# A change to a kernel

A Trainium2 kernel in Tile for eight cores. Each change is traced through the code before it is run; then its result is given, and at the end why.

## The inputs

From the reference program:

~~~python
kernel_name = 'mk_seq_postln_d1_jaxref_r4_55e439'
~~~

The reference program's inputs, by name, type and shape, before any split over the cores:

~~~text
L0_attn_x: bfloat16 [2, 2048, 256]
L0_attn_Wq: bfloat16 [1024, 256]
L0_attn_Wk: bfloat16 [1024, 256]
L0_attn_Wv: bfloat16 [256, 256]
L0_attn_Wdl: bfloat16 [192, 256]
L0_attn_Wdt: bfloat16 [16, 256]
L0_attn_Wout: bfloat16 [256, 256]
L0_attn_A_log: bfloat16 [16]
L0_attn_dt_bias: bfloat16 [16]
L0_attn_Lp: bfloat16 [16, 12]
L0_attn_ln_g: bfloat16 [256]
L0_attn_ln_b: bfloat16 [256]
L0_ffn_wf: bfloat16 [256, 256]
L0_ffn_uf: bfloat16 [256, 256]
L0_ffn_bf: bfloat16 [256]
L0_ffn_wi: bfloat16 [256, 256]
L0_ffn_ui: bfloat16 [256, 256]
L0_ffn_bi: bfloat16 [256]
L0_ffn_wc: bfloat16 [256, 256]
L0_ffn_uc: bfloat16 [256, 256]
L0_ffn_bc: bfloat16 [256]
L0_ffn_wo: bfloat16 [256, 256]
L0_ffn_uo: bfloat16 [256, 256]
L0_ffn_bo: bfloat16 [256]
L0_ffn_in_c: bfloat16 [256]
~~~

## The kernel

This version passes the check below.

~~~python
import ml_dtypes
import numpy as np
import concourse.bass as bass
from concourse import mybir
from concourse.kernels.custom_comms.mesh import tile_mesh_allgather_device
from concourse.libnrt import PhysicalAddress, get_dma_mask_from_physical
from concourse.libnrt_rust import logical_to_physical_core_id
BF = mybir.dt.bfloat16
F32 = mybir.dt.float32
AF = mybir.ActivationFunctionType
ALU = mybir.AluOpType
GROUPS = [list(range(8))]
NODES = [32, 16, 8, 4, 2, 1]
KOFF = [0, 32, 48, 56, 60, 62]
def input_shard_spec():
    return {"L0_attn_x": (None, ("core_a", "core_b", "hbm"), None)}
def core_address(logical, arm):
    return PhysicalAddress.from_phys(logical_to_physical_core_id(logical, arm.node_id_4), node_id=arm.node_id_4)
def _const_table():
    tau = np.arange(128)
    ident = np.eye(128, dtype=np.float32)
    mr = np.zeros((128, 64), np.float32)
    ml = np.zeros((128, 64), np.float32)
    for l in range(1, 7):
        for t in range(128):
            k = KOFF[l - 1] + ((t % 64) >> l)
            if t & (1 << (l - 1)):
                mr[t, k] = 1.0
            else:
                ml[t, k] = 1.0
    id64 = (np.arange(64)[None, :] == (tau % 64)[:, None]).astype(np.float32)
    deltas = []
    for l in range(1, 8):
        half = 1 << (l - 1)
        d = np.zeros((128, 128), np.float32)
        for t in range(128):
            m = ((t >> l) << l) + half
            if t & half:
                d[m : t + 1, t] = 1.0
            else:
                d[t + 1 : m, t] = 1.0
        deltas.append(d)
    deltas.append((tau[:, None] <= tau[None, :]).astype(np.float32))
    deltas.append((tau[:, None] > tau[None, :]).astype(np.float32))
    deltas.append(np.ones((128, 128), np.float32))
    return np.concatenate([ident, mr, ml, id64] + deltas, axis=1).astype(ml_dtypes.bfloat16)
SOURCES = [[0, 2, 4, 6], [0, 1, 4, 5], [0, 1, 2, 3]]
def _rank_table():
    tab = np.zeros((8, 20), np.float32)
    for p in range(8):
        tab[p, 0:8] = np.arange(8) < p
        for l, srcs in enumerate(SOURCES):
            for j, r in enumerate(srcs):
                tab[p, 8 + 4 * l + j] = 0.0 if r < p and (r >> l) == (p >> l) ^ 1 else -30000.0
    return tab
def kernel(tc, ins, outs):
    nc = tc.nc
    out = outs[0]
    I = {k[3:]: v for k, v in ins.items()}
    pid = nc.sync.partition_id()
    ctab = nc.inline_tensor(_const_table(), name="ctab")
    rtab = nc.inline_tensor(_rank_table(), name="rtab")
    NCT = 128 + 64 * 3 + 1280
    with (
        tc.sbuf_pool(name="sb", bufs=1) as sb,
        tc.sbuf_pool(name="wk", bufs=2) as wk,
        tc.sbuf_pool(name="w4", bufs=4) as w4,
        tc.psum_pool(name="pa", bufs=4) as pap,
        tc.psum_pool(name="pb", bufs=4) as pbp,
    ):
        def pm():
            return pap.tile([128, 512], F32, name="ma", tag="a")
        def pf():
            return pbp.tile([128, 512], F32, name="mb", tag="b")
        def pta():
            return pap.tile([128, 1024], BF, name="ta", tag="a")
        def ptb():
            return pbp.tile([128, 1024], BF, name="tb", tag="b")
        x_nat = sb.tile([128, 4, 256], BF, name="x_nat")
        ct = sb.tile([128, NCT], BF, name="ct")
        xT = sb.tile([128, 2, 512], BF, name="xT")
        wdT = sb.tile([128, 2, 208], BF, name="wdT")
        wvT = sb.tile([128, 2, 256], BF, name="wvT")
        wkT = sb.tile([128, 2, 1024], BF, name="wkT")
        wqT = sb.tile([128, 2, 1024], BF, name="wqT")
        woT = sb.tile([128, 2, 256], BF, name="woT")
        fT = sb.tile([128, 8, 2, 256], BF, name="fT")
        wdt_n = sb.tile([16, 256], BF, name="wdt_n")
        wdl_n = sb.tile([96, 2, 256], BF, name="wdl_n")
        bc_small = sb.tile([128, 16 + 16 + 192], BF, name="bc_small")
        gb = sb.tile([128, 2, 256], BF, name="gb")
        rm = sb.tile([128, 20], F32, name="rm")
        suf = sb.tile([128, 8, 16], F32, name="suf")
        nc.vector.memzero(suf[:, 7, :])
        vec = sb.tile([8, 128], BF, name="vec")
        bo = sb.tile([128, 256], BF, name="bo")
        nc.gpsimd.memzero(bo[:])
        nc.scalar.dma_start(out=x_nat[:], in_=I["attn_x"][:, :, :].rearrange("b (c p) d -> p (b c) d", p=128))
        nc.scalar.dma_start(out=wdt_n[:], in_=I["attn_Wdt"][:, :])
        nc.scalar.dma_start(out=wdl_n[:], in_=I["attn_Wdl"][:, :].rearrange("(o p) d -> p o d", p=96))
        nc.sync.dma_start(out=ct[:, 0:128], in_=ctab[:, 0:128])
        nc.sync.dma_start_transpose(out=wkT[:], in_=I["attn_Wk"][:, :])
        nc.sync.dma_start_transpose(out=wvT[:], in_=I["attn_Wv"][:, :])
        nc.sync.dma_start_transpose(out=wqT[:], in_=I["attn_Wq"][:, :])
        nc.sync.dma_start(out=ct[:, 128:], in_=ctab[:, 128:])
        nc.sync.dma_start(out=rm[:], in_=rtab[bass.ds(pid, 1), :].squeeze(0).partition_broadcast(128))
        nc.scalar.dma_start(out=bc_small[:, 0:16], in_=I["attn_A_log"][:].partition_broadcast(128))
        nc.scalar.dma_start(out=bc_small[:, 16:32], in_=I["attn_dt_bias"][:].partition_broadcast(128))
        nc.scalar.dma_start(out=bc_small[:, 32:224], in_=I["attn_Lp"][:, :].flatten().partition_broadcast(128))
        for i, nm in enumerate(["ffn_bf", "ffn_bi", "ffn_bc", "ffn_in_c"]):
            nc.gpsimd.dma_start(out=vec[2 * i : 2 * i + 2, :], in_=I[nm][:].rearrange("(k p) -> k p", p=128))
        nc.gpsimd.dma_start(out=bo[0:1, :], in_=I["ffn_bo"][:].unsqueeze(0))
        nc.gpsimd.dma_start(out=gb[:, 0, :], in_=I["attn_ln_g"][:].partition_broadcast(128))
        nc.gpsimd.dma_start(out=gb[:, 1, :], in_=I["attn_ln_b"][:].partition_broadcast(128))
        ident = ct[:, 0:128]
        mr = ct[:, 128:192]
        ml = ct[:, 192:256]
        id64 = ct[:, 256:320]
        def delta(i):
            return ct[:, 320 + 128 * i : 448 + 128 * i]
        ones1 = sb.tile([128, 128], BF, name="ones1")
        nc.gpsimd.memset(ones1[:], 1.0)
        warm = sb.tile([128, 512], BF, name="warm")
        nc.vector.memzero(warm[:])
        pw = pm()
        for i in range(7):
            nc.tensor.matmul(pw[:], lhsT=warm[:, 0:128], rhs=warm[:], start=True, stop=True)
        mrx = sb.tile([128, 64, 16], BF, name="mrx")
        mlx = sb.tile([128, 64, 16], BF, name="mlx")
        nc.gpsimd.tensor_copy(out=mlx[:], in_=ml.unsqueeze(2).broadcast_to([128, 64, 16]))
        nc.gpsimd.tensor_copy(out=mrx[:], in_=mr.unsqueeze(2).broadcast_to([128, 64, 16]))
        s7 = sb.tile([128, 4, 8, 2, 16], BF, name="s7")
        s8 = sb.tile([128, 2, 8, 2, 16], BF, name="s8")
        sl = sb.tile([128, 2, 3, 8, 2, 16], BF, name="sl")
        nc.vector.memzero(s7[:])
        nc.vector.memzero(s8[:])
        nc.vector.memzero(sl[:])
        mhalf = sb.tile([128, 4], F32, name="mhalf")
        nc.vector.memset(mhalf[:], -0.5)
        xr = sb.tile([128, 2, 64, 16], BF, name="xr")
        xl = sb.tile([128, 2, 64, 16], BF, name="xl")
        xr1 = sb.tile([128, 16, 2, 64], BF, name="xr1")
        xl1 = sb.tile([128, 16, 2, 64], BF, name="xl1")
        for t in (xr, xl):
            nc.vector.memzero(t[:, :, 63, :])
        for t in (xr1, xl1):
            nc.vector.memset(t[:, :, :, 63], 0.0)
        w = sb.tile([128, 4, 2, 512], BF, name="w")
        y0 = sb.tile([128, 4, 256], BF, name="y0")
        y7 = sb.tile([128, 4, 256], BF, name="y7")
        y8 = sb.tile([128, 2, 256], BF, name="y8")
        y9 = sb.tile([128, 4, 3, 256], BF, name="y9")
        nc.vector.memzero(y7[0:64])
        def ord5(ap):
            return ap.rearrange("p t (c two b q) -> p t b two c q", b=2, two=2, c=2)
        def hv(ap):
            return ap.rearrange("p (q two d) -> p two q d", two=2, d=16)
        yas = [sb.tile([128, 2, 7, 256], BF, name="ya%d" % c) for c in range(2)]
        for c in range(2):
            nc.gpsimd.memzero(yas[c][:])
        zdt = sb.tile([128, 1, 64], F32, name="zdt")
        zl = sb.tile([128, 12, 64], F32, name="zl")
        dtp = sb.tile([128, 64], F32, name="dtp")
        sp = sb.tile([128, 12, 64], BF, name="sp")
        g = sb.tile([128, 64], F32, name="g")
        gs = sb.tile([128, 2, 64], BF, name="gs")
        e = sb.tile([128, 10, 64], BF, name="e")
        a = sb.tile([128, 8, 64], BF, name="a")
        send = sb.tile([128, 288], BF, name="send")
        xrT = sb.tile([128, 4, 8, 128], BF, name="xrT")
        xlT = sb.tile([128, 4, 8, 128], BF, name="xlT")
        ev, av = ord5(e[:]), ord5(a[:])
        def build(eng, dst, src, mk, c):
            for l in range(6):
                n, k0 = NODES[l], KOFF[l]
                eng.tensor_mul(
                    out=dst[:, :, k0 : k0 + n, :],
                    in0=src[:, l, c * 32 : c * 32 + 32].rearrange("p (two u) -> p two u", two=2).unsqueeze(2).broadcast_to([128, 2, n, 16]),
                    in1=mk[:, k0 : k0 + n, :].unsqueeze(1).broadcast_to([128, 2, n, 16]))
        def masks(c, b, src, dst, eng):
            t = ptb()
            for pr in range(8):
                nc.tensor.transpose(t[:, pr * 128 : pr * 128 + 128], src[:, :, :, b * 8 + pr].rearrange("p two k -> p (two k)"), ident)
            o = dst[:, 2 * b + c].rearrange("p a b -> p (a b)")
            if eng is nc.scalar:
                return nc.scalar.copy(out=o, in_=t[:])
            return eng.tensor_copy(out=o, in_=t[:])
        with tc.manual_schedule(engines={mybir.EngineType.PE, mybir.EngineType.Pool}):
            dg = sb.tile([128, 64, 64], BF, name="dg")
            qT = sb.tile([128, 8, 512], BF, name="qT")
            kT = sb.tile([128, 8, 512], BF, name="kT")
            kn = sb.tile([128, 4, 1024], BF, name="kn")
            v = sb.tile([128, 4, 256], BF, name="v")
            v9 = sb.tile([128, 4, 256], BF, name="v9")
            v8 = sb.tile([128, 2, 256], BF, name="v8")
            v7 = sb.tile([64, 4, 256], BF, name="v7")
            every = sb.tile([128, 8, 288], BF, name="every")
            av9 = sb.tile([128, 3, 4, 16], BF, name="av9")
            xb = sb.tile([128, 4, 256], F32, name="xb")
            def diag(c):
                nc.gpsimd.tensor_mul(
                    out=dg[:, c * 32 : c * 32 + 32, :],
                    in0=id64.unsqueeze(1).broadcast_to([128, 32, 64]),
                    in1=sp[:, 0, c * 32 : c * 32 + 32].unsqueeze(2).broadcast_to([128, 32, 64]))
            def vscale(eng, dst, bc, typ, ps=slice(0, 128)):
                n = ps.stop - ps.start
                eng.tensor_mul(out=hv(dst), in0=hv(v[ps, bc, :]), in1=ev[ps, typ, bc // 2, :, bc % 2].unsqueeze(3).broadcast_to([n, 2, 8, 16]))
            def ktp(pr):
                p = pm()
                for dk in range(2):
                    nc.tensor.matmul(p[:], lhsT=wkT[:, dk, pr * 128 : pr * 128 + 128], rhs=xT[:, dk, :], start=dk == 0, stop=dk == 1)
                if pr in (2, 3, 4, 5):
                    nc.vector.tensor_copy(out=kT[:, pr, :], in_=p[:])
                else:
                    nc.scalar.copy(out=kT[:, pr, :], in_=p[:])
            def qtp(pr):
                p = pm()
                for dk in range(2):
                    nc.tensor.matmul(p[:], lhsT=wqT[:, dk, pr * 128 : pr * 128 + 128], rhs=xT[:, dk, :], start=dk == 0, stop=dk == 1)
                nc.scalar.activation(out=qT[:, pr, :], in_=p[:], func=AF.Copy, scale=0.125)
            t = ptb()
            for dk in range(2):
                for bc in range(4):
                    nc.tensor.transpose(t[:, dk * 512 + bc * 128 : dk * 512 + bc * 128 + 128], x_nat[:, bc, dk * 128 : dk * 128 + 128], ident)
            nc.vector.tensor_copy(out=xT[:].rearrange("p a b -> p (a b)"), in_=t[:])
            t = ptb()
            for dk in range(2):
                nc.tensor.transpose(t[:, dk * 208 : dk * 208 + 16], wdt_n[:, dk * 128 : dk * 128 + 128], ident[0:16, 0:16])
                for o in range(2):
                    nc.tensor.transpose(t[:, dk * 208 + 16 + o * 96 : dk * 208 + 112 + o * 96], wdl_n[:, o, dk * 128 : dk * 128 + 128], ident[0:96, 0:96])
            nc.vector.tensor_copy(out=wdT[:].rearrange("p a b -> p (a b)"), in_=t[:, 0:416])
            aexp = sb.tile([128, 16], F32, name="aexp")
            nc.scalar.activation(out=aexp[:], in_=bc_small[:, 0:16], func=AF.Exp)
            junk = sb.tile([128, 2], F32, name="junk")
            nc.scalar.activation(out=junk[:, 0:1], in_=aexp[:, 0:1], func=AF.Softplus)
            aneg = sb.tile([128, 2, 2, 2, 8], F32, name="aneg")
            for b in range(2):
                nc.vector.tensor_scalar_mul(out=aneg[:, :, :, b, :], in0=aexp[:].rearrange("p (q two) -> p two q", two=2).unsqueeze(1).broadcast_to([128, 2, 2, 8]), scalar1=-1.0)
            zv = ord5(zl[:])
            zd = ord5(zdt[:])
            ps4 = []
            for bc in range(4):
                b, c = bc // 2, bc % 2
                p = pf()
                ps4.append(p)
                for dk in range(2):
                    nc.tensor.matmul(p[:, 0:208], lhsT=xT[:, dk, bc * 128 : bc * 128 + 128], rhs=wdT[:, dk, :], start=dk == 0, stop=dk == 1)
                nc.vector.tensor_add(out=zd[:, 0, b, :, c, :], in0=p[:, 0:16].rearrange("p (q two) -> p two q", two=2), in1=bc_small[:, 16:32].rearrange("p (q two) -> p two q", two=2))
            nc.scalar.activation(out=dtp[:], in_=zdt[:, 0, :], func=AF.Softplus)
            for bc in range(4):
                b, c = bc // 2, bc % 2
                nc.vector.tensor_mul(
                    out=zv[:, 0:12, b, :, c, :].rearrange("p l two q -> p two q l"),
                    in0=ps4[bc][:, 16:208].rearrange("p (q two l) -> p two q l", two=2, l=12),
                    in1=bc_small[:, 32:224].rearrange("p (q two l) -> p two q l", two=2, l=12))
            nc.vector.tensor_mul(out=g[:], in0=dtp[:], in1=aneg[:].rearrange("p c t b q -> p (c t b q)"))
            nc.vector.tensor_copy(out=gs[:, 0], in_=g[:])
            nc.vector.tensor_sub(out=gs[:, 1], in0=g[:], in1=gs[:, 0])
            nc.scalar.activation(out=sp[:].rearrange("p a b -> p (a b)"), in_=zl[:].rearrange("p a b -> p (a b)"), func=AF.Softplus)
            nc.scalar.activation(out=junk[:, 1:2], in_=sp[:, 11, 63:64], func=AF.Exp)
            diag(0)
            for pr in range(7):
                ktp(pr)
            pe0 = pf()
            pe1 = pf()
            for l in range(7):
                o = pe0[:, l * 64 : l * 64 + 64]
                for hl in range(2):
                    nc.tensor.matmul(o, lhsT=delta(l), rhs=gs[:, hl], start=hl == 0, stop=hl == 1)
            for c, dm in ((1, 7), (0, 8)):
                o = pe0[:, 448:512].rearrange("p (c r) -> p c r", c=2)[:, c]
                for hl in range(2):
                    nc.tensor.matmul(o, lhsT=delta(dm), rhs=gs[:, hl].rearrange("p (c r) -> p c r", c=2)[:, c], start=hl == 0, stop=hl == 1)
            for ti, dm, c_in, c_out in ((0, 7, 0, 1), (1, 8, 1, 0)):
                o = pe1[:, ti * 64 : ti * 64 + 64]
                for hl in range(2):
                    nc.tensor.matmul(o, lhsT=delta(dm), rhs=gs[:, hl], start=hl == 0, stop=False)
                o2 = o.rearrange("p (c r) -> p c r", c=2)[:, c_out]
                for hl in range(2):
                    nc.tensor.matmul(o2, lhsT=delta(9), rhs=gs[:, hl].rearrange("p (c r) -> p c r", c=2)[:, c_in], start=False, stop=hl == 1)
            o = pe1[:, 128:160]
            for c in range(2):
                for hl in range(2):
                    nc.tensor.matmul(o, lhsT=delta(9), rhs=gs[:, hl].rearrange("p (c r) -> p c r", c=2)[:, c], start=c == 0 and hl == 0, stop=c == 1 and hl == 1)
            nc.scalar.activation(out=e[:, 0:8, :].rearrange("p a b -> p (a b)"), in_=pe0[:], func=AF.Exp)
            nc.scalar.activation(out=e[:, 8:10, :].rearrange("p a b -> p (a b)"), in_=pe1[:, 0:128], func=AF.Exp)
            ktp(7)
            nc.vector.tensor_mul(out=a[:], in0=sp[:, 1:9, :], in1=e[:, 0:8, :])
            build(nc.vector, xl[:], e, mlx, 0)
            build(nc.vector, xr[:], a, mrx, 0)
            for bc in range(4):
                p = pm()
                for dk in range(2):
                    nc.tensor.matmul(p[:, 0:256], lhsT=xT[:, dk, bc * 128 : bc * 128 + 128], rhs=wvT[:, dk, :], start=dk == 0, stop=dk == 1)
                nc.scalar.copy(out=v[:, bc, :], in_=p[:, 0:256])
            for b in range(2):
                vscale(nc.gpsimd, v8[:, b, :], 2 * b, 7)
            for bc in range(4):
                vscale(nc.gpsimd, v7[:, bc, :], bc, 6, slice(0, 64))
            for bc in range(4):
                t = pta()
                for pr in range(8):
                    nc.tensor.transpose(t[:, pr * 128 : pr * 128 + 128], kT[:, pr, bc * 128 : bc * 128 + 128], ident)
                if bc % 2:
                    nc.vector.tensor_copy(out=kn[:, bc, :], in_=t[:])
                else:
                    nc.scalar.copy(out=kn[:, bc, :], in_=t[:])
            for bc in range(4):
                vscale(nc.vector, v9[:, bc, :], bc, 9)
            for h2 in range(2):
                ps = slice(64 * h2, 64 * h2 + 64)
                nc.vector.tensor_copy(out=send[ps, 256:272], in_=pe1[ps, 128 + 16 * h2 : 144 + 16 * h2])
                nc.vector.tensor_sub(out=send[ps, 272:288], in0=pe1[ps, 128 + 16 * h2 : 144 + 16 * h2], in1=send[ps, 256:272])
            for pr in range(4):
                qtp(pr)
            for b in range(2):
                masks(0, b, xl, xlT, nc.vector)
            p9 = pf()
            for b in range(2):
                for pr in range(8):
                    for c in range(2):
                        bc = 2 * b + c
                        nc.tensor.matmul(p9[:, b * 256 + pr * 32 : b * 256 + pr * 32 + 32], lhsT=kn[:, bc, pr * 128 : pr * 128 + 128], rhs=v9[:, bc, pr * 32 : pr * 32 + 32], start=c == 0, stop=c == 1)
            for h2 in range(2):
                ps = slice(64 * h2, 64 * h2 + 64)
                nc.vector.tensor_copy(out=send[ps, 0:256].rearrange("p (d q) -> p q d", d=16), in_=p9[ps, :].rearrange("p (q two d) -> p two q d", two=2, d=16)[:, h2])
            tile_mesh_allgather_device(tc, every[:], send[:], "R p f -> S p R f", replica_groups=GROUPS)
            nc.sync.dma_start_transpose(out=woT[:], in_=I["attn_Wout"][:, :])
            FW = [(0, "wf"), (4, "uf"), (1, "wi"), (5, "ui"), (2, "wc"), (6, "uc"), (3, "wo"), (7, "uo")]
            def late(src, dst, sc, mk, first, ws):
                for l in range(6):
                    n, k0 = NODES[l], KOFF[l]
                    (nc.vector if l < first else nc.gpsimd).tensor_mul(
                        out=src[:, :, :, k0 : k0 + n],
                        in0=sc[:, l, 32:64].rearrange("p (two u) -> p u two", two=2).unsqueeze(3).broadcast_to([128, 16, 2, n]),
                        in1=mk[:, k0 : k0 + n].unsqueeze(1).unsqueeze(1).broadcast_to([128, 16, 2, n]))
                for b in range(2):
                    nc.sync.dma_start_transpose(out=dst[:, 2 * b + 1], in_=src[:, b * 8 : b * 8 + 8].rearrange("p u two k -> p (u two k)"))
                for i, nm in ws:
                    nc.sync.dma_start_transpose(out=fT[:, i, :, :], in_=I["ffn_" + nm][:, :])
            late(xr1, xrT, a, mr, 1, FW[:1])
            late(xl1, xlT, e, ml, 0, FW[1:])
            diag(1)
            nc.gpsimd.tensor_add(out=xb[:], in0=x_nat[:], in1=gb[:, 1, :].unsqueeze(1).broadcast_to([128, 4, 256]))
            for b in range(2):
                masks(0, b, xr, xrT, nc.vector if b else nc.scalar)
            for pr in range(4, 8):
                qtp(pr)
            def tiles(bc, pool=False):
                b, c = bc // 2, bc % 2
                sco = [pm(), pm()]
                for pr in range(8):
                    for blk in range(2):
                        op = slice(64 * blk, 64 * blk + 64)
                        tk = slice(bc * 128 + blk * 64, bc * 128 + blk * 64 + 64)
                        for par in range(2):
                            rp = slice(64 * par, 64 * par + 64)
                            nc.tensor.matmul(sco[par][op, pr * 64 : pr * 64 + 64], lhsT=kT[rp, pr, tk], rhs=qT[rp, pr, tk], start=True, stop=True)
                sc = []
                for par in range(2):
                    sc.append(w4.tile([128, 512], BF, name="sc"))
                    nc.scalar.copy(out=sc[par][:], in_=sco[par][:])
                yield
                msk = [pm(), pm()]
                for pr in range(8):
                    for blk in range(2):
                        op = slice(64 * blk, 64 * blk + 64)
                        tb = slice(blk * 64, blk * 64 + 64)
                        for par in range(2):
                            rp = slice(64 * par, 64 * par + 64)
                            nc.tensor.matmul(msk[par][op, pr * 64 : pr * 64 + 64], lhsT=xlT[rp, bc, pr, tb], rhs=xrT[rp, bc, pr, tb], start=pr == 0, stop=False, skip_group_check=True)
                for par in range(2):
                    d0 = c * 32 + par * 16 + b * 8
                    nc.tensor.matmul(msk[par][:], lhsT=ident, rhs=dg[:, d0 : d0 + 8, :], start=False, stop=True, skip_group_check=True)
                yield
                nc.vector.tensor_mul(out=w[:, bc, 0, :], in0=msk[0][:], in1=sc[0][:])
                yield
                if pool:
                    mk = wk.tile([128, 512], BF, name="mk")
                    nc.scalar.copy(out=mk[:], in_=msk[1][:])
                    yield
                    nc.gpsimd.tensor_mul(out=w[:, bc, 1, :], in0=mk[:], in1=sc[1][:])
                else:
                    nc.vector.tensor_mul(out=w[:, bc, 1, :], in0=msk[1][:], in1=sc[1][:])
            def values(bc):
                pv = [pm(), pm()]
                for h in range(16):
                    for blk in range(2):
                        op = slice(64 * blk, 64 * blk + 64)
                        nc.tensor.matmul(pv[blk][op, h * 16 : h * 16 + 16], lhsT=w[op, bc, h % 2, (h // 2) * 64 : (h // 2) * 64 + 64], rhs=v[op, bc, h * 16 : h * 16 + 16], start=True, stop=True)
                for blk in range(2):
                    op = slice(64 * blk, 64 * blk + 64)
                    nc.scalar.copy(out=y0[op, bc, :], in_=pv[blk][op, 0:256])
            def level78(bc):
                q7 = pf()
                for pr in range(8):
                    nc.tensor.matmul(q7[64:128, pr * 32 : pr * 32 + 32], lhsT=qT[:, pr, bc * 128 + 64 : bc * 128 + 128], rhs=s7[:, bc, pr].rearrange("p a b -> p (a b)"), start=True, stop=True)
                nc.vector.tensor_mul(
                    out=hv(y7[64:128, bc, :]),
                    in0=hv(q7[64:128, 0:256]),
                    in1=av[64:128, 6, bc // 2, :, bc % 2].unsqueeze(3).broadcast_to([64, 2, 8, 16]))
                if bc % 2 == 1:
                    yield
                    b = bc // 2
                    q8 = pf()
                    for pr in range(8):
                        nc.tensor.matmul(q8[:, pr * 32 : pr * 32 + 32], lhsT=qT[:, pr, bc * 128 : bc * 128 + 128], rhs=s8[:, b, pr].rearrange("p a b -> p (a b)"), start=True, stop=True)
                    nc.vector.tensor_mul(
                        out=hv(y8[:, b, :]),
                        in0=hv(q8[:, 0:256]),
                        in1=av[:, 7, b, :, 1].unsqueeze(3).broadcast_to([128, 2, 8, 16]))
            x2 = sb.tile([128, 4, 256], BF, name="x2")
            x2T = sb.tile([128, 2, 512], BF, name="x2T")
            def stats(src, r):
                st = wk.tile([128, 6], F32, name="st")
                nc.vector.bn_stats(out=st[:], in_=src)
                yield
                mv = wk.tile([128, 2], F32, name="mv")
                nc.vector.bn_aggr(out=mv[:], in_=st[:])
                yield
                rs = wk.tile([128, 1], F32, name="rs")
                nc.vector.tensor_scalar_add(out=rs[:], in0=mv[:, 1:2], scalar1=1e-5)
                nc.gpsimd.tensor_tensor(out=rs[:], in0=rs[:], in1=mhalf[:, 0:1], op=ALU.pow)
                r[:] = [mv, rs]
            def finish(bc):
                b = bc // 2
                for hh in range(2):
                    p = pf()
                    pl = p[:, 0:384].rearrange("p (l q x) -> p l q x", l=3, q=4)
                    for pr in range(4):
                        nc.tensor.matmul(pl[:, :, pr, :], lhsT=qT[:, hh * 4 + pr, bc * 128 : bc * 128 + 128], rhs=sl[:, b, :, hh * 4 + pr].rearrange("p l a b -> p l (a b)"), start=True, stop=True)
                    nc.vector.tensor_mul(
                        out=y9[:, bc, :, hh * 128 : hh * 128 + 128].rearrange("p l (g d) -> p l g d", d=16),
                        in0=p[:, 0:384].rearrange("p (l g d) -> p l g d", l=3, d=16),
                        in1=av9[:, :, bc, hh * 8 : hh * 8 + 8].unsqueeze(3).broadcast_to([128, 3, 8, 16]))
                    yield
                srcs = [y0[:, bc], y7[:, bc]] + ([y8[:, b]] if bc % 2 else []) + [y9[:, bc, l] for l in range(3)]
                p = pf()
                for hf in range(2):
                    for i, s in enumerate(srcs):
                        nc.tensor.matmul(p[:, hf * 128 : hf * 128 + 128], lhsT=s[:, hf * 128 : hf * 128 + 128], rhs=ident, start=i == 0, stop=i == len(srcs) - 1)
                yT = wk.tile([128, 256], BF, name="yT")
                nc.scalar.copy(out=yT[:], in_=p[:, 0:256])
                yield
                po = pf()
                for hf in range(2):
                    nc.tensor.matmul(po[:, 0:256], lhsT=yT[:, hf * 128 : hf * 128 + 128], rhs=woT[:, hf, :], start=hf == 0, stop=False)
                nc.tensor.matmul(po[:, 0:256], lhsT=ident, rhs=x_nat[:, bc, :], start=False, stop=True)
                o = wk.tile([128, 256], F32, name="o")
                yield
                r = []
                yield from stats(po[:, 0:256], r)
                yield
                mv, rs = r
                nc.vector.scalar_tensor_tensor(out=o[:], in0=po[:, 0:256], scalar=mv[:, 0:1], in1=gb[:, 0, :], op0=ALU.subtract, op1=ALU.mult)
                yield
                nc.vector.scalar_tensor_tensor(out=o[:], in0=o[:], scalar=rs[:], in1=xb[:, bc, :], op0=ALU.mult, op1=ALU.add)
                yield
                yield from stats(o[:], r)
                yield
                mv, rs = r
                if bc % 2:
                    nc.vector.tensor_scalar(out=x2[:, bc, :], in0=o[:], scalar1=mv[:, 0:1], scalar2=rs[:], op0=ALU.subtract, op1=ALU.mult)
                else:
                    nm = wk.tile([128, 1], F32, name="nm")
                    nc.vector.scalar_tensor_tensor(out=nm[:], in0=mv[:, 0:1], scalar=-1.0, in1=rs[:], op0=ALU.mult, op1=ALU.mult)
                    nc.scalar.activation(out=x2[:, bc, :], in_=o[:], func=AF.Identity, scale=rs[:], bias=nm[:])
                yield
                t = ptb()
                for dk in range(2):
                    nc.tensor.transpose(t[:, dk * 128 : dk * 128 + 128], x2[:, bc, dk * 128 : dk * 128 + 128], ident)
                yield
                nc.scalar.activation(out=x2T[:, :, bc * 128 : bc * 128 + 128], in_=t[:, 0:256].rearrange("p (a b) -> p a b", a=2), func=AF.Copy)
            c1 = sb.tile([128, 2, 2, 128], BF, name="c1")
            c2 = sb.tile([128, 2, 2, 128], BF, name="c2")
            yo = sb.tile([128, 2, 2, 256], BF, name="yo")
            def ffn_step(c, step):
                tk = (2 * step + c) * 128
                pg = [pm(), pm()]
                bias = b6 if step else b60
                nc.tensor.matmul(pg[0][:], lhsT=ident, rhs=bias[:, 0:4].unsqueeze(2).broadcast_to([128, 4, 128]), start=True, stop=False, skip_group_check=True)
                nc.tensor.matmul(pg[1][:, 0:256], lhsT=ident, rhs=bias[:, 4:6].unsqueeze(2).broadcast_to([128, 2, 128]), start=True, stop=False, skip_group_check=True)
                def part(w0, rhs, last):
                    for q in range(3):
                        for mo in range(2):
                            c0 = (q % 2) * 256 + mo * 128
                            for k in range(2):
                                nc.tensor.matmul(pg[q // 2][:, c0 : c0 + 128], lhsT=fT[:, w0 + q, k, mo * 128 : mo * 128 + 128], rhs=rhs[:, k], start=False, stop=last and k == 1, skip_group_check=True)
                yield
                if step:
                    part(4, c1[:, c], False)
                    yield
                part(0, x2T[:, :, tk : tk + 128], True)
                yield
                fi = wk.tile([128, 2, 256], BF, name="fi")
                gg = wk.tile([128, 256], BF, name="gg")
                nc.scalar.activation(out=fi[:].rearrange("p a b -> p (a b)"), in_=pg[0][:], func=AF.Sigmoid)
                nc.scalar.activation(out=gg[:], in_=pg[1][:, 0:256], func=AF.Tanh)
                yield
                ig = wk.tile([128, 256], BF, name="ig")
                fc = wk.tile([128, 256], BF, name="fc")
                prev = c1[:, c] if step else c0b[:]
                nc.vector.tensor_mul(out=fc[:], in0=fi[:, 0, :], in1=prev.rearrange("p a b -> p (a b)"))
                yield
                nc.vector.tensor_mul(out=ig[:], in0=fi[:, 1, :], in1=gg[:])
                yield
                nc.vector.tensor_add(out=(c2 if step else c1)[:, c].rearrange("p a b -> p (a b)"), in0=ig[:], in1=fc[:])
            def ffn_out(c):
                os = [pf()[:, 0:256] for b in range(2)]
                for b in range(2):
                    bc = 2 * b + c
                    nc.tensor.matmul(os[b], lhsT=ones1[:], rhs=bo[:], start=True, stop=False)
                    for dk in range(2):
                        nc.tensor.matmul(os[b], lhsT=x2T[:, dk, bc * 128 : bc * 128 + 128], rhs=fT[:, 3, dk, :], start=False, stop=False)
                yield
                for b in range(2):
                    for mk in range(2):
                        nc.tensor.matmul(os[b], lhsT=c2[:, c, mk, :], rhs=fT[:, 7, mk, :], start=False, stop=mk == 1)
                yield
                hh = [wk.tile([128, 256], BF, name="hh") for b in range(2)]
                for b in range(2):
                    nc.scalar.activation(out=hh[b][:], in_=os[b], func=AF.Tanh)
                    yield
                r = [[], []]
                g = [stats(hh[b][:], r[b]) for b in range(2)]
                add = lambda b: nc.vector.tensor_add(out=hh[b][:], in0=hh[b][:], in1=x2[:, 2 * b + c, :])
                add(0)
                nx(g[0])
                add(1)
                nx(g[0])
                nx(g[0])
                nx(g[1])
                nx(g[1])
                nx(g[1])
                for b in range(2):
                    yield
                    mv, rs = r[b]
                    nc.vector.tensor_scalar(out=yo[:, c, b, :], in0=hh[b][:], scalar1=mv[:, 0:1], scalar2=rs[:], op0=ALU.subtract, op1=ALU.mult)
            ov = out[:, :, :].rearrange("b (r c p) d -> p r b c d", r=8, c=2, p=128)
            def store(c):
                ya = yas[c]
                for arm in tc.SwitchCoreId([mybir.EngineType.Pool, mybir.EngineType.SP]):
                    rank = arm.logical % 8
                    node = arm.logical - rank
                    root = core_address(node, arm)
                    if rank:
                        for b in range(2):
                            cc.remote_dma(
                                ya[:, b, rank - 1, :], yo[:, c, b, :], remote_sem=cc.sems[2 * c + b],
                                pid=root.pnc, routing_id=root.rid, dma_engine_mask=get_dma_mask_from_physical(arm.pa.phys, root.phys))
                    else:
                        n = sum(bin(get_dma_mask_from_physical(core_address(node + r, arm).phys, root.phys)).count("1") for r in range(1, 8))
                        cc.wait_entry_barrier(synchronizes=[ya[:]])
                        for b in range(2):
                            nc.sync.dma_start(out=ov[:, 0, b, c, :], in_=yo[:, c, b, :])
                        for b in range(2):
                            cc.wait_inc(cc.sems[2 * c + b], n, acquire=[ya[:, b]])
                            nc.sync.dma_start(out=ov[:, 1:8, b, c, :], in_=ya[:, b])
            f = [finish(bc) for bc in range(4)]
            def nx(gen, n=1):
                for i in range(n):
                    next(gen, None)
            def s7_mm(b):
                p = pf()
                for c in range(2):
                    bc = 2 * b + c
                    for pr in range(8):
                        nc.tensor.matmul(p[:, c * 256 + pr * 32 : c * 256 + pr * 32 + 32], lhsT=kn[0:64, bc, pr * 128 : pr * 128 + 128], rhs=v7[:, bc, pr * 32 : pr * 32 + 32], start=True, stop=True)
                return p
            def s7_out(b, p):
                for h2 in range(2):
                    ps = slice(64 * h2, 64 * h2 + 64)
                    nc.vector.tensor_copy(out=s7[ps, 2 * b : 2 * b + 2, :, h2, :].rearrange("p a q d -> p (a q) d"), in_=p[ps, :].rearrange("p (q two d) -> p two q d", two=2, d=16)[:, h2])
            def s8_all():
                p = pf()
                for b in range(2):
                    for pr in range(8):
                        nc.tensor.matmul(p[:, b * 256 + pr * 32 : b * 256 + pr * 32 + 32], lhsT=kn[:, 2 * b, pr * 128 : pr * 128 + 128], rhs=v8[:, b, pr * 32 : pr * 32 + 32], start=True, stop=True)
                for h2 in range(2):
                    ps = slice(64 * h2, 64 * h2 + 64)
                    nc.scalar.copy(out=s8[ps, :, :, h2, :].rearrange("p a q d -> p (a q) d"), in_=p[ps, :].rearrange("p (q two d) -> p two q d", two=2, d=16)[:, h2])
            tot = sb.tile([128, 8, 16], F32, name="tot")
            exx = sb.tile([128, 12, 16], F32, name="exx")
            cf = sb.tile([128, 12, 16], BF, name="cf")
            ts = sb.tile([128, 12, 256], BF, name="ts")
            def exponents():
                nc.vector.tensor_add(out=tot[:], in0=every[:, :, 256:272], in1=every[:, :, 272:288])
                nc.vector.tensor_mul(out=suf[:, 0:7, :], in0=tot[:, 1:8, :], in1=rm[:, 1:8].unsqueeze(2).broadcast_to([128, 7, 16]))
                for n in (1, 2, 4):
                    g8 = suf[:].rearrange("p (k two n) q -> p k two n q", two=2, n=n)
                    nc.vector.tensor_add(out=g8[:, :, 0], in0=g8[:, :, 0], in1=g8[:, :, 1, 0:1].broadcast_to([128, 4 // n, n, 16]))
                picks = [lambda t: t.rearrange("p (k two) q -> p k two q", two=2)[:, :, 0],
                         lambda t: t.rearrange("p (h two k) q -> p h two k q", h=2, two=2)[:, :, 0],
                         lambda t: t[:, 0:4]]
                for l in range(3):
                    split = (lambda t: t.rearrange("p (h k) q -> p h k q", h=2)) if l == 1 else (lambda t: t)
                    off = split(rm[:, 8 + 4 * l : 12 + 4 * l].unsqueeze(2))
                    src = picks[l](suf[:])
                    nc.vector.tensor_add(out=split(exx[:, 4 * l : 4 * l + 4]), in0=src, in1=off.broadcast_to(list(src.shape)))
            def scaled_states():
                for l in (2, 1, 0):
                    for h in range(2):
                        r0 = 4 * l + 2 * h
                        ra, rb = SOURCES[l][2 * h : 2 * h + 2]
                        nc.vector.tensor_mul(
                            out=ts[:, r0 : r0 + 2, :].rearrange("p r (d q) -> p r d q", d=16),
                            in0=every[:, ra : rb + 1 : rb - ra, 0:256].rearrange("p r (d q) -> p r d q", d=16),
                            in1=cf[:, r0 : r0 + 2].unsqueeze(2).broadcast_to([128, 2, 16, 16]))
            held = []
            def keep_warm(n):
                p = pf()
                held.append(p)
                for i in range(n):
                    nc.tensor.matmul(p[:], lhsT=warm[:, 0:128], rhs=warm[:], start=True, stop=True)
            def combine(l):
                p = held.pop() if held else pf()
                for j in range(4):
                    nc.tensor.matmul(p[:, 0:256], lhsT=ident, rhs=ts[:, 4 * l + j, :], start=j == 0, stop=j == 3)
                for h2 in range(2):
                    ps = slice(64 * h2, 64 * h2 + 64)
                    src = p[ps, 0:256].rearrange("p (d b q) -> p b q d", d=16, b=2)
                    nc.scalar.copy(out=sl[ps, :, l, :, h2, :], in_=src)
            def bias0():
                p = pf()
                for q in range(3):
                    for mo in range(2):
                        for k in range(2):
                            nc.tensor.matmul(p[:, q * 2 + mo : q * 2 + mo + 1], lhsT=fT[:, 4 + q, k, mo * 128 : mo * 128 + 128], rhs=vecT[:, 6 + k : 7 + k], start=k == 0, stop=k == 1)
                nc.vector.tensor_add(out=b60[:], in0=p[:, 0:6], in1=b6[:, 0:6])
            vecT = sb.tile([128, 8], BF, name="vecT")
            b6 = vecT
            c0b = sb.tile([128, 2, 128], BF, name="c0b")
            b60 = sb.tile([128, 6], BF, name="b60")
            def vectors():
                t = ptb()
                nc.tensor.transpose(t[:, 0:8], vec[:], ident[0:8, 0:8])
                nc.scalar.copy(out=vecT[:], in_=t[:, 0:8])
                nc.gpsimd.tensor_copy(out=c0b[:], in_=vecT[:, 6:8].unsqueeze(2).broadcast_to([128, 2, 128]))
            def lambdas():
                for bc in range(4):
                    b, c = bc // 2, bc % 2
                    nc.vector.tensor_mul(
                        out=av9[:, :, bc, :].rearrange("p l (q two) -> p l two q", two=2),
                        in0=ord5(sp[:])[:, 9:12, b, :, c, :],
                        in1=ev[:, 8, b, :, c, :].unsqueeze(1).broadcast_to([128, 3, 2, 8]))
            def states7():
                for b in range(2):
                    s7_out(b, s7_mm(b))
            def factors():
                nc.scalar.activation(out=cf[:], in_=exx[:], func=AF.Exp)
                nc.scalar.activation(out=junk[:, 0:1], in_=aexp[:, 0:1], func=AF.Sigmoid)
            tg = {bc: tiles(bc, bc == 1) for bc in range(4)}
            lg = {bc: level78(bc) for bc in range(4)}
            ctx = tc.collective(replica_groups=GROUPS, shared_outs=[y[:] for y in yas], sems=4)
            f00, f01, f10, f11 = ffn_step(0, 0), ffn_step(0, 1), ffn_step(1, 0), ffn_step(1, 1)
            with tc.manual_schedule(engines={mybir.EngineType.PE, mybir.EngineType.Pool, mybir.EngineType.DVE, mybir.EngineType.Activation}):
                lambdas()
                states7()
                exponents()
                s8_all()
                nx(tg[0], 4)
                keep_warm(3)
                nx(tg[2])
                factors()
                nx(tg[2])
                scaled_states()
                nx(tg[2], 2)
                combine(2)
                combine(1)
                combine(0)
                nx(lg[0])
                nx(lg[1], 2)
                nx(f[0], 2)
                values(0)
                nx(f[2], 2)
                nx(lg[2])
                values(2)
                nx(f[1], 2)
                nx(f[0])
                nx(f[3], 2)
                nx(tg[1])
                nx(tg[1])
                nx(f[0])
                nx(tg[1])
                nx(f[0])
                nx(tg[1], 2)
                nx(f[2])
                nx(f[0])
                nx(lg[3])
                nx(f[0])
                nx(lg[3])
                nx(f[0])
                vectors()
                nx(f[2])
                values(1)
                nx(f[0])
                nx(f[2])
                nx(tg[3])
                nx(f[0])
                nx(f[2])
                nx(tg[3])
                nx(f[2])
                nx(f[0])
                nx(f[2])
                nx(f[0])
                nx(f[1])
                nx(tg[3])
                nx(f[0])
                nx(f[2])
                nx(tg[3])
                bias0()
                nx(f[2])
                nx(f[1])
                nx(f[2])
                nx(f[1])
                nx(f[2])
                nx(f[0], 2)
                values(3)
                nx(f[1])
                nx(f00)
                nx(f[2])
                nx(f[1])
                nx(f[1])
                nx(f00)
                nx(f00)
                nx(f[1], 2)
                nx(f[3])
                nx(f[1])
                nx(f01)
                nx(f00)
                nx(f[1])
                nx(f00, 2)
                nx(f[3])
                nx(f10)
                nx(f[2], 2)
                nx(f[3])
                nx(f01)
                nx(f[1])
                nx(f[3], 2)
                nx(f[1], 2)
                nx(f[3])
                nx(f01)
                nx(f01)
                nx(f10)
                cc = ctx.__enter__()
                nx(f[3], 2)
                nx(f01)
                nx(f[3])
                nx(f01)
                nx(f[3])
                nx(f01)
                nx(f10)
                o0, o1 = ffn_out(0), ffn_out(1)
                nx(o0)
                nx(f11)
                nx(o0)
                nx(f10, 2)
                nx(f[3])
                nx(f10)
                nx(f[3])
                nx(f11)
                nx(o0)
                nx(f[3])
                nx(o0)
                nx(f11)
                nx(o0)
                nx(o1)
                nx(o0)
                nx(f11, 4)
                nx(o0)
                store(0)
                nx(o1, 6)
                store(1)
            ctx.__exit__(None, None, None)
~~~

## The check

Each version is built for the chip and then run in the instruction-level simulator with its race detector on. The run must end, and the outputs must be finite and agree with the reference within bounds. A version can fail by a data race, a semaphore race, a deadlock, NaN or inf, wrong values, a read of memory that it has not written, or a refusal by the build. The simulator fills memory that was never written with NaN and refuses most reads of bytes that still belong to an earlier tile. Tile gives a tile its slot at its first write; tiles of one tag take their slots in the order in which the code first writes them, while other ready work may be reordered; a deadlock over slots is found when the kernel is built.

## Change 1, to the kernel above

~~~diff
--- before.py
+++ after.py
@@ -682,34 +682,31 @@
                 nx(tg[1])
                 nx(f[0])
                 nx(tg[1])
-                nx(f[0])
-                nx(tg[1], 2)
-                nx(f[2])
-                nx(f[0])
+                nx(f[0], 2)
+                nx(f[2])
+                nx(f[0])
+                nx(tg[1])
                 nx(lg[3])
                 nx(f[0])
                 nx(lg[3])
                 nx(f[0])
                 vectors()
-                nx(f[2])
                 values(1)
-                nx(f[0])
                 nx(f[2])
                 nx(tg[3])
-                nx(f[0])
-                nx(f[2])
                 nx(tg[3])
-                nx(f[2])
-                nx(f[0])
-                nx(f[2])
-                nx(f[0])
+                nx(f[0])
+                nx(f[2])
+                nx(f[0])
+                nx(f[2])
+                nx(f[0])
+                bias0()
+                nx(f[2])
                 nx(f[1])
                 nx(tg[3])
                 nx(f[0])
                 nx(f[2])
                 nx(tg[3])
-                bias0()
-                nx(f[2])
                 nx(f[1])
                 nx(f[2])
                 nx(f[1])
@@ -717,12 +714,11 @@
                 nx(f[0], 2)
                 values(3)
                 nx(f[1])
+                nx(f[2])
+                nx(f[1])
                 nx(f00)
-                nx(f[2])
-                nx(f[1])
-                nx(f[1])
-                nx(f00)
-                nx(f00)
+                nx(f[1])
+                nx(f00, 2)
                 nx(f[1], 2)
                 nx(f[3])
                 nx(f[1])
~~~

### Trace

1. Hunks in order.
 - Hunk 1a, after the third `nx(tg[1])`: `nx(tg[1], 2)` goes and one later `nx(tg[1])` comes. It touches `mk`, `w[:, 1, 1, :]` and the stage of `f[0]`.
 - Hunk 1b, around `vectors()`/`values(1)`: `nx(f[2])` and `nx(f[0])` go.
 - Hunk 1c, the `tg[3]` stretch: the `f[0]`/`f[2]` steps are rearranged, and `bias0()` with one `nx(f[2])` moves up. It touches tags "b", `mv`, `rs`, `o`.
 - Hunk 2, after `values(3)`: `f00` steps move behind `f[2]`/`f[1]`; it touches tag "a" through `pg`.

2. Every stage is a generator step, so a dropped `nx` drops instructions. `tiles(bc, pool)` with `bc == 1` takes the pool branch. Its steps are: (1) `sco` matmuls and `sc` copies; (2) `msk` matmuls; (3) `tensor_mul(out=w[:, bc, 0, :] ...)`; (4) `nc.scalar.copy(out=mk[:], in_=msk[1][:])`; (5) `nc.gpsimd.tensor_mul(out=w[:, bc, 1, :], in0=mk[:], in1=sc[1][:])`. Five advances are needed.

3. Does `tg[1]` still get five? Before: 1 + 1 + 1 + 2 = 5. After: 1 + 1 + 1 + 1 = 4, the last one just before `nx(lg[3])`. No later line advances `tg[1]`. Step (5) is therefore never emitted: `mk` is filled and nothing reads it.

4. Does anything else write `w[:, 1, 1, :]`? `w` comes from `sb.tile([128, 4, 2, 512], BF, name="w")` without a memset, unlike `s7`, `s8`, `sl` and part of `y7`. The only writers are in `tiles`, each for its own `bc`. `tg[0]` gets 4, `tg[2]` 1 + 1 + 2 = 4 and `tg[3]` 4, all complete without the pool branch. So bytes `w[:, 1, 1, 0:512]` have no writer.

5. Who reads them? `values(1)` uses `lhsT=w[op, bc, h % 2, (h // 2) * 64 : ...]`. At `h = 0` it reads `w[op, 1, 0, 0:64]`, written by step (3). At `h = 1` it reads `w[0:64, 1, 1, 0:64]`, never written; `h = 15` reads `w[op, 1, 1, 448:512]`, likewise. All odd heads are affected on every schedule. `sb` has `bufs=1` and `w` keeps its own name, so no earlier tile supplies these bytes; they hold the simulator's NaN fill. The product would go through `pv` into `y0[:, 1]` and then `finish(1)`.

6. Counts of `finish`. Its steps: 1–2 `hh` halves, 3 `yT`, 4 `po`, 5 bn_stats, 6 bn_aggr, 7 `rs`, 8 subtract, 9 add, 10–12 second stats, 13 `x2`, 14 transpose, 15 `x2T`. Fifteen are needed.
 - `f[0]` after: 2, 3, 4, 6, 7, 8, 9, then 10, 11, 12, 13, and 15 by `nx(f[0], 2)`. Complete.
 - `f[1]`: 2, 3, 4, 5, 6, 7, 8, 10, 11, 12, 13, 15. Complete.
 - `f[2]`: six `nx(f[2])` leave hunk 1 and four come in; hunk 2 only moves one. After: 2, 3, 4, 5, 6, 7, 8, 9, 10, 11, then `nx(f[2], 2)` gives 13. Steps 14 and 15 are lost.

7. Consequence of 13: `x2T[:, :, 256:384]` has no writer. `ffn_step(0, 1)` has `tk = (2 * 1 + 0) * 128 = 256` and reads it in `part(0, x2T[:, :, tk : tk + 128], True)`; `ffn_out(0)` with `b = 1` reads it also. This is a second unwritten read, later than `values(1)`.

8. Could slots deadlock the build first? For `mv`, two slots: `f[0]` writes at 6 and reads last at 8; its second at 11 precedes `f[2]` at 6, which takes the first slot. `f[1]` at 6 follows `f[0]` at 13; `f[2]` at 11 follows its own 8; `f[1]` at 11 follows its own 8; `f[3]` at 6 follows `f[2]` at 13. For `rs`, `f[2]` at 7 follows `f[0]` at 9, `f[1]` at 7 follows `f[0]` at 13, and `f[2]` at 12 follows `f[1]` at 9. `o` goes `f[0]`, `f[2]`, `f[1]`, `f[3]`, each reuse after a step 13. No cycle appears.

9. PSUM tags. In "b", `po` of `f[2]` and of `f[1]` overlap, two of four slots, leaving two for `bias0` and `t`. In "a", two adjacent `nx(tg[3])` want two `sco` and two `msk`, four slots, with `values(1)` already evacuated by its `y0` copies. `bias0()` still follows `vectors()`, which writes `vecT`. `f00` gets 1 + 2 + 1 + 2 = 6, complete.

10. Weighing: slot order looks sound, so the build probably completes. The unwritten `w[:, 1, 1, :]` in `values(1)` is certain and earliest; `x2T` comes after. The fault is a read of never-written memory. Its NaN fill would otherwise show as non-finite values, so E is the near alternative. Forecast: G.

Verdict before the run: it reads memory that it has not written, or goes out of bounds (chance of passing: 2 in 100).

### Result

The version read memory that it had not written, or went out of bounds.

~~~text
concourse.bass_interp.WorkerFailure: Worker process crashed during simulation: 1 (exit code 1), 2 (exit code 1), 3 (exit code 1), 4 (exit code 1), 5 (exit code 1), 6 (exit code 1), 7 (exit code 1), 8 (exit code 1)
Worker 1 raised RuntimeError: Attempt to read data for sbuf tensor w_181 (id: 35) accessed memory that's uninitialized
(The other workers' errors are in this exception's `raised`, and on stderr.)
~~~

## Trying a fix

Steps 3 to 5 found this: `w_181` is `w`, read by `values(1)` although `tg[1]` gets four of five advances. Steps 6 and 7 found the same slip in `f[2]`, 13 of 15. A repair supplies one advance before `values(1)` and two before `f01` reads `x2T`.

~~~diff
--- before.py
+++ after.py
@@ -686,5 +686,5 @@
                 nx(f[2])
                 nx(f[0])
-                nx(tg[1])
+                nx(tg[1], 2)
                 nx(lg[3])
                 nx(f[0])
@@ -715,5 +715,5 @@
                 values(3)
                 nx(f[1])
-                nx(f[2])
+                nx(f[2], 3)
                 nx(f[1])
                 nx(f00)
~~~

`tg[1]` reaches five before `values(1)`, and `f[2]` stands at 13 before `f00` starts and at 15 after `nx(f[2], 2)`, ahead of the third `f01` step. The new risk is slots: at most two `mv` and two `rs` tiles are live around the added steps, and `f[2]` frees its `mv`, `rs` and `o` before `f[1]` writes its `rs` and `o`. The other generator counts come out complete, so a pass is likely. Chance of passing: 91 in 100.

The patched version passed the check.

The pass confirms the completed `tg[1]` and `f[2]` counts together; neither edit was run alone, so the run does not prove either by itself. Nothing ran on a chip. The patch cures the fault and keeps the regrouped `tg[3]` steps and the earlier `bias0()`. Hunk 2 is kept as well: steps 12 and 13 of `f[2]` come before step 7 of `f[1]` on the hand-ordered engines, as they did before the change.

## Why change 1 failed

The deciding rule comes from the code: a generator step that is not advanced emits nothing. That a read of unwritten SBUF is refused comes from the check and its message. Before the change, the pair of advances in `nx(tg[1], 2)` protected the odd heads. A chip would be harmed too: the matmuls of `values(1)` would take whatever SBUF holds there (not run).

The trace in hindsight. Step 3 decided it, by counting `tg[1]` at 4 of 5; steps 4 and 5 made it certain. Step 9 is false in "`po` of `f[2]` and of `f[1]` overlap": `f[2]` reaches step 8, the last read of its `po`, two lines before `f[1]` reaches step 4, and at `bias0()` `f[1]` stands at 2 with no `po`. The slot doubts are eased, since simulation began and so the build found no deadlock. Steps 6 and 7 recount right. The run stopped at `w`, so it does not show that second fault; the patched version gives `f[2]` 15 advances and lacks it.

To carry over. When a change reorders hand-placed `nx` calls on generators, recount the advances each generator gets against its own yields, including a branch such as `pool` that adds one, before tracing slots.
